# A change to a kernel

A Trainium2 kernel in Tile for eight cores. Each change is traced through the code before it is run; then its result is given, and at the end why.

## The inputs

From the reference program:

~~~python
kernel_name = 'mk_prb_d2_jaxref_r8_d37282'
~~~

The reference program's inputs, by name, type and shape, before any split over the cores:

~~~text
L0_attn_x: bfloat16 [2, 512, 256]
L0_attn_wq_idx: bfloat16 [256, 2048]
L0_attn_wk_idx: bfloat16 [256, 128]
L0_attn_w_iw: bfloat16 [256, 16]
L0_attn_wq: bfloat16 [256, 2048]
L0_attn_wk: bfloat16 [256, 128]
L0_attn_wv: bfloat16 [256, 128]
L0_attn_wo: bfloat16 [2048, 256]
L0_ffn_w_router: bfloat16 [256, 8]
L0_ffn_w_gate: bfloat16 [8, 256, 512]
L0_ffn_w_up: bfloat16 [8, 256, 512]
L0_ffn_w_down: bfloat16 [8, 512, 256]
L1_attn_A_log: bfloat16 [256, 16]
L1_attn_D_skip: bfloat16 [256]
L1_attn_W_x: bfloat16 [256, 96]
L1_attn_W_dt: bfloat16 [64, 256]
L1_attn_b_dt: bfloat16 [256]
L1_ffn_w_gate: bfloat16 [256, 1024]
L1_ffn_w_up: bfloat16 [256, 1024]
L1_ffn_w_down: bfloat16 [1024, 256]
~~~

## The kernel

This version passes the check below. Lines that stand in the diff are not repeated here, as marked.

~~~python
import numpy as np
import ml_dtypes
import concourse.bass as bass
import concourse.tile as tile
from concourse import mybir
F32 = mybir.dt.float32
BF = mybir.dt.bfloat16
H16 = mybir.dt.float16
ALU = mybir.AluOpType
ACTF = mybir.ActivationFunctionType
ALL = ("core_a", "core_b", "hbm")
GRP = [list(range(8))]
NEG = -1.0e30
def input_shard_spec():
    return {
        "L0_attn_x": ("core_a", None, None),
        "L0_ffn_w_gate": (ALL, None, None),
        "L0_ffn_w_up": (ALL, None, None),
        "L0_ffn_w_down": (ALL, None, None),
        "L1_attn_A_log": (("core_b", "hbm"), None),
        "L1_attn_W_dt": (None, ("core_b", "hbm")),
        "L1_attn_b_dt": (("core_b", "hbm"),),
    }
def _tables():
    p = np.arange(128)
    eye = np.eye(128, dtype=np.float32)
    cbf = np.concatenate([eye, NEG * eye], 1).astype(ml_dtypes.bfloat16)
    sumsel = (p[:, None] // 16 == np.arange(8)[None]).astype(np.float32)
    c16 = np.concatenate([eye, sumsel], 1).astype(np.float16)
    j, r, i = np.meshgrid(np.arange(4), np.arange(4), np.arange(32), indexing="ij")
    key = (128 * j + 4 * i + r).reshape(-1)
    mask = np.stack([(key[None] > (4 * p + rr)[:, None]) for rr in range(4)]).astype(ml_dtypes.bfloat16)
    ids = np.zeros((4, 128, 2, 2, 128), np.float16)
    for dg in range(4):
        for c in range(64):
            d = 64 * dg + c
            for th in range(2):
                ids[dg, d % 128, th, d // 128, 64 * th + c] = 1.0
    return cbf, c16, eye, mask, ids.reshape(4, 128, 512)
def kernel(tc, ins, outs):
    nc = tc.nc
    out = outs[0]
    v, s, g, t_, sy = nc.vector, nc.scalar, nc.gpsimd, nc.tensor, nc.sync
    cbf_d, c16_d, eye_d, mask_d, ids_d = [nc.inline_tensor(a, name=f"tab{i}") for i, a in enumerate(_tables())]
    from contextlib import ExitStack
    with ExitStack() as st:
# ... lines 47 to 82 stand in the diff
        mhalf = W.tile([128, 4], F32, name="mhalf")
        g.memset(mhalf[:], -0.5)
        def stats(src, mv):
            st6 = R.tile([128, 6], F32, name="st6", tag="st6")
            v.bn_stats(out=st6[:], in_=src)
            v.bn_aggr(out=mv, in_=st6[:])
        def rstd(var, n, nm):
            ve = R.tile([128, n], F32, name=nm + "e", tag=f"ve{n}")
            v.tensor_scalar(out=ve[:], in0=var, scalar1=1e-5, scalar2=None, op0=ALU.add)
            rs = R.tile([128, n], F32, name=nm + "r", tag=f"rs{n}")
            g.tensor_tensor(out=rs[:], in0=ve[:], in1=mhalf[:, 0:n], op=ALU.pow)
            return rs
        def norm(dst, src, mean, rs):
            v.tensor_scalar(out=dst, in0=src, scalar1=mean, scalar2=rs, op0=ALU.subtract, op1=ALU.mult)
        xo = A.tile([128, 256], BF, name="xo")
        v.tensor_copy(xo[:], xball[:, bass.ds(r_v, 1), :].squeeze(1))
        mv1 = A.tile([128, 2], F32, name="mv1")
        stats(xo[:], mv1[:])
        rs1 = rstd(mv1[:, 1:2], 1, "ln1")
        mvb = A.tile([128, 4, 2], F32, name="mvb")
        for r in range(4):
# ... lines 104 to 121 stand in the diff
            for r in range(4):
                t_.transpose(tq[:, r, :], xnb[:, r, k * 128:(k + 1) * 128], ident16)
            dst = xb[:, k, :].rearrange("p (j r i) -> p r j i", j=4, r=4)
            src = tq[:].rearrange("p r (j i) -> p r j i", j=4)
            if k == 0:
                s.copy(out=dst, in_=src)
            else:
                v.tensor_copy(dst, src)
        xall = A.tile([128, 8, 256], H16, name="xall")
        with tc.collective(replica_groups=GRP, shared_outs=[xall[:]], sems=1, stream="g1") as cc:
# ... lines 132 to 166 stand in the diff
        alog = W.tile([128, 8], BF, name="alog")
        dsk = W.tile([128, 2], BF, name="dsk")
# ... lines 169 to 176 stand in the diff
        iw = A.tile([128, 24], F32, name="iw")
        v.tensor_copy(iw[:], lg[:])
# ... lines 179 to 204 stand in the diff
            if h % 2 == 0:
# ... lines 206 to 214 stand in the diff
        cur = ips
        for q in range(4):
            v.max(out=m8[:, q, :], in_=cur[:])
            if q < 3:
                nxt = wk0 if q % 2 == 0 else wk1
                v.match_replace(out=nxt[:], in_to_replace=m8[:, q, :], in_values=cur[:], imm_value=-3.0e38)
                cur = nxt
# ... lines 222 to 283 stand in the diff
        ex = A.tile([128, 8], F32, name="ex")
        nmx = A.tile([128, 1], F32, name="nmx")
        v.tensor_scalar(out=nmx[:], in0=mx[:, 0:1], scalar1=-1.0, scalar2=None, op0=ALU.mult)
# ... lines 287 to 354 stand in the diff
        stats(x1[:], mv2[:])
        rs2 = rstd(mv2[:, 1:2], 1, "ln2")
        xn2 = A.tile([128, 256], H16, name="xn2")
        norm(xn2[:], x1[:], mv2[:, 0:1], rs2[:])
        tp = ps("tp2", (128, 2, 128), H16)
        for k in range(2):
            t_.transpose(tp[:, k, :], xn2[:, k * 128:(k + 1) * 128], ident16)
        xn2T = A.tile([128, 2, 128], H16, name="xn2T")
        s.copy(out=xn2T[:], in_=tp[:])
        xall2 = A.tile([128, 8, 256], H16, name="xall2")
        with tc.collective(replica_groups=GRP, shared_outs=[xall2[:]], sems=1, stream="g3") as cc:
            (sem,) = cc.sems
            inc = cc.remote_dma_broadcast_einops(xall2[:], xn2T[:].rearrange("p k t -> p (k t)"), remote_sem=sem, repeat="R p f -> S p R f")
# ... lines 368 to 378 stand in the diff
                        mm(o[:, j, :], wt[:, k, gh, j, :], xn2T[:, k, :], k == 0, k == 1)
# ... lines 380 to 386 stand in the diff
        zp = ps("zp", (128, 256))
        for th in range(2):
            for k in range(2):
                mm(zp[:].rearrange("p (t r) -> p t r", r=4), wz[:, th, k, :], xt(k, th), th + k == 0, th + k == 2)
        xs = ps("xs", (128, 256))
        for th in range(2):
            for k in range(2):
                mm(xs[:].rearrange("p (t r) -> p t r", r=4), ids[:, th, k, :], xt(k, th), th + k == 0, th + k == 2)
        az = A.tile([128, 256], F32, name="az")
# ... lines 396 to 445 stand in the diff
                mm(dr[:, th * 256:(th + 1) * 256], exd[:, 8 * th + i].rearrange("p d n -> p (d n)"), dt16[:], True, True)
            for th in range(2):
                mm(ur[:, th * 256:(th + 1) * 256], exd[:, 8 * th + i].rearrange("p d n -> p (d n)"), u16[:], True, True)
            dA = R.tile([128, 512], F32, name="dA", tag="dA")
            s.activation(dA[:], dr[:], ACTF.Exp, scale=negA[:, i:i + 1])
            dB = R.tile([128, 512], BF, name="dB", tag="dB")
            if i == 0:
                v.tensor_tensor(out=dB[:], in0=ur[:], in1=bc[:, 0, :], op=ALU.mult)
            else:
# ... lines 455 to 484 stand in the diff
~~~

## The check

Each version is built for the chip and then run in the instruction-level simulator with its race detector on. The run must end, and the outputs must be finite and agree with the reference within bounds. A version can fail by a data race, a semaphore race, a deadlock, NaN or inf, wrong values, a read of memory that it has not written, or a refusal by the build. The simulator fills memory that was never written with NaN and refuses most reads of bytes that still belong to an earlier tile. Tile gives a tile its slot at its first write; tiles of one tag take their slots in the order in which the code first writes them, while other ready work may be reordered; a deadlock over slots is found when the kernel is built. The race detector takes semaphore waits and drains, with what follows from them, as order. Queue order serves between TensorE's matmuls and transposes, except in the row-tile case below; on another engine it does not order a compute instruction's write after an earlier compute instruction's read, whatever the distance. It also counts as data races, when nothing orders them, two engines on one PSUM bank and 32-partition quadrant, reads included; two matmuls from different row tiles of one tiling mode into one bank and quadrant; and two Pool instructions in which different Q7 cores both read or both write the same 16 partitions, the cores being counted from each operand's start partition. A wait on an engine's compute instruction covers its earlier compute instructions. Most reads of SBUF or PSUM bytes last written under another tensor's name are refused, padding included.

## Change 1, to the kernel above

~~~diff
--- before.py
+++ after.py
@@ -47,36 +47,43 @@
         W = st.enter_context(tc.sbuf_pool(name="w", bufs=1))
         A = st.enter_context(tc.sbuf_pool(name="a", bufs=1))
         R = st.enter_context(tc.sbuf_pool(name="rot", bufs=4))
-        PS = st.enter_context(tc.psum_pool(name="ps", bufs=6))
+        PS = st.enter_context(tc.psum_pool(name="ps", bufs=4))
+        PM = st.enter_context(tc.psum_pool(name="pm", bufs=3))
         PA = st.enter_context(tc.psum_pool(name="pa", bufs=1))
+        st.enter_context(tc.manual_schedule())
         def ps(name, shape=(128, 512), dt=F32):
             return PS.tile(list(shape), dt, name=name, tag="mm")
+        def pm(name, shape=(128, 512), dt=F32):
+            return PM.tile(list(shape), dt, name=name, tag="mo")
         def mm(o, l, r, start, stop, **k):
             return t_.matmul(o, lhsT=l, rhs=r, start=start, stop=stop, **k)
-        r_v = v.snap(v.partition_id() % 4)
-        b4_t = t_.snap((t_.partition_id() // 4) * 4)
+        def kpn(nm):
+            return ins[nm][:, :].rearrange("(k p) n -> p k n", p=128)
         xball = W.tile([128, 4, 256], BF, name="xball")
         xsrc = ins["L0_attn_x"][0].rearrange("(p r) d -> p r d", r=4)
         sy.dma_start(out=xball[:, 0:2], in_=xsrc[:, 0:2])
         s.dma_start(out=xball[:, 2:4], in_=xsrc[:, 2:4])
+        r_v = v.snap(v.partition_id() % 4)
         eye32 = W.tile([128, 128], F32, name="eye32")
         s.dma_start(out=eye32[:], in_=eye_d[:, :])
         c16 = W.tile([128, 136], H16, name="c16")
         sy.dma_start(out=c16[:], in_=c16_d[:, :])
         wsm = W.tile([128, 2, 24], BF, name="wsm")
-        s.dma_start(out=wsm[:, :, 0:16], in_=ins["L0_attn_w_iw"][:, :].rearrange("(k p) n -> p k n", p=128))
-        s.dma_start(out=wsm[:, :, 16:24], in_=ins["L0_ffn_w_router"][:, :].rearrange("(k p) n -> p k n", p=128))
+        s.dma_start(out=wsm[:, :, 0:16], in_=kpn("L0_attn_w_iw"))
+        s.dma_start(out=wsm[:, :, 16:24], in_=kpn("L0_ffn_w_router"))
+        s.preload_act_table_set("silu_and_others")
         wqi = W.tile([128, 2, 2048], BF, name="wqi")
-        wqi_d = ins["L0_attn_wq_idx"][:, :].rearrange("(k p) n -> p k n", p=128)
+        wkk = W.tile([128, 2, 384], BF, name="wkk")
         for q in range(4):
-            sy.dma_start(out=wqi[:, :, q * 512:(q + 1) * 512], in_=wqi_d[:, :, q * 512:(q + 1) * 512])
-        wkk = W.tile([128, 2, 384], BF, name="wkk")
-        sy.dma_start(out=wkk[:, :, 0:128], in_=ins["L0_attn_wk_idx"][:, :].rearrange("(k p) n -> p k n", p=128))
+            sy.dma_start(out=wqi[:, :, q * 512:(q + 1) * 512], in_=kpn("L0_attn_wq_idx")[:, :, q * 512:(q + 1) * 512])
+            if q == 1:
+                sy.dma_start(out=wkk[:, :, 0:128], in_=kpn("L0_attn_wk_idx"))
+        cbf = W.tile([128, 256], BF, name="cbf")
+        sy.dma_start(out=cbf[:], in_=cbf_d[:, :])
         r_s = sy.partition_id() % 4
         c01 = W.tile([128, 512], BF, name="c01")
         sy.dma_start(out=c01[:], in_=mask_d[bass.ds(r_s, 1), :, :].squeeze(0))
-        cbf = W.tile([128, 256], BF, name="cbf")
-        sy.dma_start(out=cbf[:], in_=cbf_d[:, :])
+        b4_t = t_.snap((t_.partition_id() // 4) * 4)
         ident16 = c16[:, 0:128]
         identbf = cbf[:, 0:128]
         negid = cbf[:, 128:256]
@@ -104,18 +111,20 @@
             stats(xball[:, r, :], mvb[:, r, :])
         rsb = rstd(mvb[:, :, 1], 4, "lnb")
         xn32 = A.tile([128, 256], F32, name="xn32")
-        with tc.high_priority():
-            norm(xn32[:], xo[:], mv1[:, 0:1], rs1[:])
+        norm(xn32[:], xo[:], mv1[:, 0:1], rs1[:])
+        w32 = W.tile([128, 2, 24], F32, name="w32")
+        v.tensor_copy(w32[:], wsm[:])
         tp = ps("tp", (128, 2, 128))
         for k in range(2):
             t_.transpose(tp[:, k, :], xn32[:, k * 128:(k + 1) * 128], eye32[:])
         xnT = A.tile([128, 2, 128], H16, name="xnT")
         s.copy(out=xnT[:], in_=tp[:])
-        xnT32 = A.tile([128, 2, 128], F32, name="xnT32")
-        v.tensor_copy(xnT32[:], tp[:])
+        s.copy(out=wkk[0:1, 0, 128:129], in_=xnT[0:1, 0, 0:1])
         xnb = A.tile([128, 4, 256], H16, name="xnb")
         for r in range(4):
             norm(xnb[:, r, :], xball[:, r, :], mvb[:, r, 0:1], rsb[:, r:r + 1])
+        xnT32 = A.tile([128, 2, 128], F32, name="xnT32")
+        v.tensor_copy(xnT32[:], tp[:])
         xb = A.tile([128, 2, 512], H16, name="xb")
         for k in range(2):
             tq = ps("tq", (128, 4, 128), H16)
@@ -132,35 +141,24 @@
             (sem,) = cc.sems
             inc = cc.remote_dma_broadcast_einops(xall[:], xnT[:].rearrange("p k t -> p (k t)"), remote_sem=sem, repeat="R p f -> S p R f")
             cc.wait_inc(sem, inc, acquire=[xall[:]])
-        def later(t):
-            s.copy(out=t, in_=xnT[0:1, 0, 0:1])
         wq = W.tile([128, 2, 2048], BF, name="wq")
-        wq_d = ins["L0_attn_wq"][:, :].rearrange("(k p) n -> p k n", p=128)
-        later(wkk[0:1, 0, 128:129])
         for q, nm in ((1, "L0_attn_wk"), (2, "L0_attn_wv")):
-            sy.dma_start(out=wkk[:, :, q * 128:(q + 1) * 128], in_=ins[nm][:, :].rearrange("(k p) n -> p k n", p=128))
-        for q in range(2):
-            sy.dma_start(out=wq[:, :, q * 1024:(q + 1) * 1024], in_=wq_d[:, :, q * 1024:(q + 1) * 1024])
+            sy.dma_start(out=wkk[:, :, q * 128:(q + 1) * 128], in_=kpn(nm))
         wge = W.tile([128, 2, 512], BF, name="wge")
         sy.dma_start(out=wge[:], in_=ins["L0_ffn_w_gate"][0].rearrange("(k p) n -> p k n", p=128))
         wue = W.tile([128, 2, 512], BF, name="wue")
         sy.dma_start(out=wue[:], in_=ins["L0_ffn_w_up"][0].rearrange("(k p) n -> p k n", p=128))
+        for q in range(4):
+            sy.dma_start(out=wq[:, :, q * 512:(q + 1) * 512], in_=kpn("L0_attn_wq")[:, :, q * 512:(q + 1) * 512])
         wde = W.tile([128, 4, 256], BF, name="wde")
         sy.dma_start(out=wde[:], in_=ins["L0_ffn_w_down"][0].rearrange("(k p) n -> p k n", p=128))
         wo = W.tile([128, 16, 256], BF, name="wo")
-        sy.dma_start(out=wo[:], in_=ins["L0_attn_wo"][:, :].rearrange("(h p) n -> p h n", p=128))
+        for q in range(2):
+            sy.dma_start(out=wo[:, 8 * q:8 * q + 8, :], in_=ins["L0_attn_wo"][1024 * q:1024 * q + 1024, :].rearrange("(h p) n -> p h n", p=128))
         wx = W.tile([128, 2, 96], BF, name="wx")
-        sy.dma_start(out=wx[:], in_=ins["L1_attn_W_x"][:, :].rearrange("(k p) n -> p k n", p=128))
+        sy.dma_start(out=wx[:], in_=kpn("L1_attn_W_x"))
         wdt = W.tile([64, 64], BF, name="wdt")
         sy.dma_start(out=wdt[:], in_=ins["L1_attn_W_dt"][:, :])
-        wg2 = W.tile([128, 2, 1024], BF, name="wg2")
-        sy.dma_start(out=wg2[:], in_=ins["L1_ffn_w_gate"][:, :].rearrange("(k p) n -> p k n", p=128))
-        wu2 = W.tile([128, 2, 1024], BF, name="wu2")
-        sy.dma_start(out=wu2[:], in_=ins["L1_ffn_w_up"][:, :].rearrange("(k p) n -> p k n", p=128))
-        wd2 = W.tile([128, 2, 4, 256], BF, name="wd2")
-        sy.dma_start(out=wd2[:], in_=ins["L1_ffn_w_down"][:, :].rearrange("(h p j) n -> p h j n", p=128, j=4))
-        ids = W.tile([128, 2, 2, 128], H16, name="ids")
-        sy.dma_start(out=ids[:], in_=ids_d[bass.ds(r_s, 1), :, :].squeeze(0).rearrange("p (h k n) -> p h k n", h=2, k=2))
         bdt = W.tile([128, 1], BF, name="bdt")
         for q in range(2):
             sy.dma_start(out=bdt[q * 64:(q + 1) * 64, :], in_=ins["L1_attn_b_dt"][:].unsqueeze(1))
@@ -169,8 +167,32 @@
         with nc.allow_non_contiguous_dma(reason="tiny tables"):
             sy.dma_start(out=alog[:], in_=ins["L1_attn_A_log"][:, :].rearrange("(i d) n -> (d n) i", i=8))
             sy.dma_start(out=dsk[:], in_=ins["L1_attn_D_skip"][:].rearrange("(k p) -> p k", p=128))
-        w32 = W.tile([128, 2, 24], F32, name="w32")
-        v.tensor_copy(w32[:], wsm[:])
+        wg2 = W.tile([128, 2, 1024], BF, name="wg2")
+        sy.dma_start(out=wg2[:], in_=kpn("L1_ffn_w_gate"))
+        wu2 = W.tile([128, 2, 1024], BF, name="wu2")
+        sy.dma_start(out=wu2[:], in_=kpn("L1_ffn_w_up"))
+        ids = W.tile([128, 2, 2, 128], H16, name="ids")
+        sy.dma_start(out=ids[:], in_=ids_d[bass.ds(r_s, 1), :, :].squeeze(0).rearrange("p (h k n) -> p h k n", h=2, k=2))
+        wd2 = W.tile([128, 2, 4, 256], BF, name="wd2")
+        sy.dma_start(out=wd2[:], in_=ins["L1_ffn_w_down"][:, :].rearrange("(h p j) n -> p h j n", p=128, j=4))
+        def proj_mm(wt, q, nm):
+            o = ps(nm)
+            for hh in range(4):
+                h = 4 * q + hh
+                for k in range(2):
+                    mm(o[:, hh * 128:(hh + 1) * 128], wt[:, k, h * 128:(h + 1) * 128], xnT[:, k, :], k == 0, k == 1)
+            return o
+        def evac(eng, dst, src):
+            if eng == "s":
+                s.copy(out=dst, in_=src)
+            else:
+                v.tensor_copy(dst, src)
+        qiT = A.tile([128, 2048], H16, name="qiT")
+        kiT = A.tile([128, 512], H16, name="kiT")
+        def qi(q, eng):
+            o = proj_mm(wqi, q, "qi")
+            evac(eng, qiT[:, q * 512:(q + 1) * 512], o[:])
+        qi(0, "s")
         lg = PA.tile([128, 24], F32, name="lg", tag="pa0")
         for k in range(2):
             mm(lg[:], xnT32[:, k, :], w32[:, k, :], k == 0, k == 1)
@@ -179,26 +201,14 @@
         diag = A.tile([128, 16, 128], H16, name="diag")
         for h in range(16):
             g.tensor_scalar(out=diag[:, h, :], in0=ident16, scalar1=iw[:, h:h + 1], scalar2=1.0, op0=ALU.mult, op1=ALU.mult)
-        def proj(wt, dst, nm, engs):
-            for q in range(4):
-                o = ps(nm)
-                for hh in range(4):
-                    h = 4 * q + hh
-                    for k in range(2):
-                        mm(o[:, hh * 128:(hh + 1) * 128], wt[:, k, h * 128:(h + 1) * 128], xnT[:, k, :], k == 0, k == 1)
-                if engs[q] == "s":
-                    s.copy(out=dst[:, q * 512:(q + 1) * 512], in_=o[:])
-                else:
-                    v.tensor_copy(dst[:, q * 512:(q + 1) * 512], o[:])
-        qiT = A.tile([128, 2048], H16, name="qiT")
-        kiT = A.tile([128, 512], H16, name="kiT")
         o = ps("ki")
         for k in range(2):
             mm(o[:], wkk[:, k, 0:128], xb[:, k, :], k == 0, k == 1)
         s.copy(out=kiT[:], in_=o[:])
-        proj(wqi, qiT, "qi", "svsv")
+        qi(1, "v")
         ips = PA.tile([128, 512], F32, name="ips", tag="pa0")
-        for h in range(16):
+        rls = {}
+        def L(h):
             o = ps("L")
             mm(o[:], qiT[:, h * 128:(h + 1) * 128], kiT[:], True, True)
             rl = R.tile([128, 512], H16, name="rl", tag="rl")
@@ -206,9 +216,17 @@
                 s.activation(rl[:], o[:], ACTF.Relu)
             else:
                 v.tensor_scalar(out=rl[:], in0=o[:], scalar1=0.0, scalar2=None, op0=ALU.max)
-            mm(ips[:], diag[:, h, :], rl[:], h == 0, h == 15)
-            if h == 8:
-                mm(ips[:], negid, c01[:], False, False)
+            rls[h] = rl
+        L(0)
+        L(1)
+        qi(2, "s")
+        L(2)
+        qi(3, "v")
+        mm(ips[:], negid, c01[:], True, False)
+        for h in range(16):
+            mm(ips[:], diag[:, h, :], rls[h][:], False, h == 15)
+            if h + 3 < 16:
+                L(h + 3)
         m8 = A.tile([128, 4, 8], F32, name="m8")
         wk0 = A.tile([128, 512], F32, name="wk0")
         wk1 = A.tile([128, 512], F32, name="wk1")
@@ -222,62 +240,86 @@
         m01 = A.tile([128, 512], BF, name="m01")
         v.scalar_tensor_tensor(out=m01[:], in0=ips[:], scalar=m8[:, 3, 7:8], in1=c01[:], op0=ALU.is_ge, op1=ALU.is_gt)
         pT = A.tile([128, 4, 16, 128], BF, name="pT")
-        for j in range(1, 4):
-            g.memset(pT[:, j, :, 0:32 * j], 0.0)
         vaug = A.tile([128, 4, 129], BF, name="vaug")
         g.memset(vaug[:, :, 128:129], 1.0)
         kT = A.tile([128, 512], H16, name="kT")
+        qT = A.tile([128, 2048], H16, name="qT")
+        hT = A.tile([128, 4, 1024], BF, name="hT")
+        def unit(u, direct):
+            gg, ht = divmod(u, 4)
+            og = pm("eg")
+            ou = pm("eu")
+            for o, wt in ((og, wge), (ou, wue)):
+                for k in range(2):
+                    mm(o[:], wt[:, k, ht * 128:(ht + 1) * 128], xall[:, 4 * gg:4 * gg + 4, k * 128:(k + 1) * 128], k == 0, k == 1)
+            sg = R.tile([128, 512], BF, name="sg", tag="hh")
+            s.activation(sg[:], og[:], ACTF.Silu)
+            dst = hT[:, ht, gg * 512:(gg + 1) * 512]
+            if direct:
+                v.tensor_tensor(out=dst, in0=ou[:], in1=sg[:], op=ALU.mult)
+            else:
+                us = R.tile([128, 512], BF, name="eus", tag="us")
+                s.copy(out=us[:], in_=ou[:])
+                g.tensor_tensor(out=dst, in0=us[:], in1=sg[:], op=ALU.mult)
+        def qp(q, eng):
+            o = proj_mm(wq, q, "q")
+            evac(eng, qT[:, q * 512:(q + 1) * 512], o[:])
         o = ps("k")
         for k in range(2):
             mm(o[:], wkk[:, k, 128:256], xb[:, k, :], k == 0, k == 1)
         s.copy(out=kT[:], in_=o[:])
-        qT = A.tile([128, 2048], H16, name="qT")
-        proj(wq, qT, "q", "ssss")
+        for u in range(5):
+            unit(u, False)
+            if u < 4:
+                qp(u, "sssv"[u])
+        for j in range(1, 4):
+            g.memset(pT[:, j, :, 0:32 * j], 0.0)
         o = ps("v")
         for j in range(4):
             for k in range(2):
                 mm(o[:, j * 128:(j + 1) * 128], xb[:, k, j * 128:(j + 1) * 128], wkk[:, k, 256:384], k == 0, k == 1)
-        s.copy(out=vaug[:, :, 0:128], in_=o[:].rearrange("p (j d) -> p j d", j=4))
-        scale = float(128 ** -0.5)
-        HG = [4, 4, 8, 16]
-        qv = qT[:].rearrange("p (h t) -> p h t", h=16)
-        for j in range(4):
-            n = 128 - 32 * j
-            for h0 in range(0, 16, HG[j]):
-                nh = HG[j]
-                o = ps("S")
-                ov = o[:, 0:nh * n].rearrange("p (h t) -> p h t", h=nh)
-                mm(ov, kT[:, j * 128:(j + 1) * 128], qv[:, h0:h0 + nh, 32 * j:128], True, True)
-                s.activation(pT[:, j, h0:h0 + nh, 32 * j:128], ov, ACTF.Exp, scale=scale)
+        v.tensor_copy(vaug[:, :, 0:128], o[:].rearrange("p (j d) -> p j d", j=4))
         mt = ps("mt", (128, 4, 128), BF)
         for j in range(4):
             t_.transpose(mt[:, j, :], m01[:, j * 128:(j + 1) * 128], identbf)
         mT = A.tile([128, 4, 128], BF, name="mT")
         v.tensor_copy(mT[:], mt[:])
-        for h0 in (0, 8):
-            for j in range(4):
-                pv = pT[:, j, h0:h0 + 8, 32 * j:128]
-                eng = g if j == 3 else v
-                eng.tensor_tensor(out=pv, in0=pv, in1=mT[:, j, 32 * j:128].unsqueeze(1).broadcast_to([128, 8, 128 - 32 * j]), op=ALU.mult)
-        on = A.tile([128, 16, 128], BF, name="on")
-        rden = A.tile([128, 16], F32, name="rden")
-        oT = A.tile([128, 16, 128], BF, name="oT")
-        x1p = PA.tile([128, 256], F32, name="x1p", tag="pa1")
-        for h0 in range(0, 16, 3):
-            nh = min(3, 16 - h0)
-            o = ps("o", (128, 3, 129))
-            for hh in range(nh):
-                for j in range(4):
-                    mm(o[:, hh, :], pT[:, j, h0 + hh, :], vaug[:, j, :], j == 0, j == 3)
-            v.reciprocal(out=rden[:, h0:h0 + nh], in_=o[:, 0:nh, 128])
-            v.tensor_tensor(out=on[:, h0:h0 + nh, :], in0=o[:, 0:nh, 0:128], in1=rden[:, h0:h0 + nh].unsqueeze(2).broadcast_to([128, nh, 128]), op=ALU.mult)
-        for q in range(4):
-            o = ps("oT", (128, 4, 128), BF)
-            for hh in range(4):
-                t_.transpose(o[:, hh, :], on[:, 4 * q + hh, :], identbf)
-            s.copy(out=oT[:, 4 * q:4 * q + 4, :], in_=o[:])
-            for hh in range(4):
-                mm(x1p[:], oT[:, 4 * q + hh, :], wo[:, 4 * q + hh, :], q + hh == 0, False)
+        for u in range(5, 8):
+            unit(u, True)
+        s.preload_act_table_set("natural_log_exp_and_others")
+        scale = float(128 ** -0.5)
+        qv = qT[:].rearrange("p (h t) -> p h t", h=16)
+        ys = A.tile([128, 8, 256], BF, name="ys")
+        def S(j, h0, nh):
+            n = 128 - 32 * j
+            o = ps("S")
+            ov = o[:, 0:nh * n].rearrange("p (h t) -> p h t", h=nh)
+            mm(ov, kT[:, j * 128:(j + 1) * 128], qv[:, h0:h0 + nh, 32 * j:128], True, True)
+            s.activation(pT[:, j, h0:h0 + nh, 32 * j:128], ov, ACTF.Exp, scale=scale)
+        def keep(j, h0, nh, eng):
+            pv = pT[:, j, h0:h0 + nh, 32 * j:128]
+            eng.tensor_tensor(out=pv, in0=pv, in1=mT[:, j, 32 * j:128].unsqueeze(1).broadcast_to([128, nh, 128 - 32 * j]), op=ALU.mult)
+        def down(q, eng):
+            o = pm("ey", (128, 2, 256))
+            for hh in range(2):
+                Rr = 2 * q + hh
+                for ht in range(4):
+                    mm(o[:, hh, :], hT[:, ht, Rr * 128:(Rr + 1) * 128], wde[:, ht, :], ht == 0, ht == 3)
+            evac(eng, ys[:, 2 * q:2 * q + 2, :], o[:])
+        for hf_ in range(2):
+            b0 = 8 * hf_
+            S(0, b0, 4)
+            S(0, b0 + 4, 4)
+            keep(0, b0, 8, v)
+            down(2 * hf_, "v")
+            S(1, b0, 4)
+            S(1, b0 + 4, 4)
+            keep(1, b0, 8, v)
+            S(2, b0, 8)
+            keep(2, b0, 8, v)
+            down(2 * hf_ + 1, "v")
+            S(3, b0, 8)
+            keep(3, b0, 8, v)
         rt = iw[:, 16:24]
         mx = A.tile([128, 8], F32, name="mx")
         v.max(out=mx[:], in_=rt)
@@ -287,68 +329,83 @@
         s.activation(ex[:], rt, ACTF.Exp, bias=nmx[:])
         comb = A.tile([128, 8], F32, name="comb")
         csum = A.tile([128, 1], F32, name="csum")
-        v.scalar_tensor_tensor(out=comb[:], in0=rt, scalar=mx[:, 1:2], in1=ex[:], op0=ALU.is_ge, op1=ALU.mult)
-        v.tensor_reduce(out=csum[:], in_=comb[:], axis=mybir.AxisListType.X, op=ALU.add)
         crec = A.tile([128, 1], F32, name="crec")
-        v.reciprocal(out=crec[:], in_=csum[:])
-        v.tensor_scalar(out=comb[:], in0=comb[:], scalar1=crec[:], scalar2=None, op0=ALU.mult)
         dcomb = A.tile([128, 8, 128], BF, name="dcomb")
-        for e in range(8):
-            g.tensor_scalar(out=dcomb[:, e, :], in0=identbf, scalar1=comb[:, e:e + 1], scalar2=1.0, op0=ALU.mult, op1=ALU.mult)
-        hT = A.tile([128, 4, 1024], BF, name="hT")
-        ys = A.tile([128, 8, 256], BF, name="ys")
-        for gg in range(2):
-            for ht in range(4):
-                og = ps("eg")
-                ou = ps("eu")
-                for o, wt in ((og, wge), (ou, wue)):
-                    for k in range(2):
-                        mm(o[:], wt[:, k, ht * 128:(ht + 1) * 128], xall[:, 4 * gg:4 * gg + 4, k * 128:(k + 1) * 128], k == 0, k == 1)
-                sg = R.tile([128, 512], BF, name="sg", tag="hh")
-                s.activation(sg[:], og[:], ACTF.Silu)
-                v.tensor_tensor(out=hT[:, ht, gg * 512:(gg + 1) * 512], in0=ou[:], in1=sg[:], op=ALU.mult)
-            for q in range(2 * gg, 2 * gg + 2):
-                o = ps("ey", (128, 2, 256))
-                for hh in range(2):
-                    Rr = 2 * q + hh
-                    for ht in range(4):
-                        mm(o[:, hh, :], hT[:, ht, Rr * 128:(Rr + 1) * 128], wde[:, ht, :], ht == 0, ht == 3)
-                s.copy(out=ys[:, 2 * q:2 * q + 2, :], in_=o[:])
+        negA = A.tile([128, 8], F32, name="negA")
+        s.activation(negA[:], alog[:], ACTF.Exp)
         yr = A.tile([128, 8, 256], BF, name="yr")
         with tc.collective(replica_groups=GRP, shared_outs=[yr[:]], sems=1, stream="g2") as cc:
             (sem,) = cc.sems
             inc = cc.remote_dma_broadcast_einops(yr[:], ys[:], remote_sem=sem, rearrange="R p S f -> S p R f")
             cc.wait_inc(sem, inc, acquire=[yr[:]])
         exd = W.tile([128, 16, 8, 16], H16, name="exd")
+        wxr = W.tile([128, 2, 2, 8, 16], BF, name="wxr")
+        wxT = W.tile([64, 2, 128], BF, name="wxT")
+        wz = W.tile([128, 2, 2, 128], H16, name="wz")
+        bdt32 = A.tile([128, 1], F32, name="bdt32")
+        dmat = A.tile([128, 2, 256], H16, name="dmat")
+        dskf = A.tile([128, 2], F32, name="dskf")
         g.tensor_copy(exd[:], ident16.rearrange("p (i d) -> p i d", d=8).unsqueeze(3).broadcast_to([128, 16, 8, 16]))
-        wxr = W.tile([128, 2, 2, 8, 16], BF, name="wxr")
         for k in range(2):
             g.tensor_copy(wxr[:, k], wx[:, k, 64:96].rearrange("p (q n) -> p q n", q=2).unsqueeze(2).broadcast_to([128, 2, 8, 16]))
-        wxT = W.tile([64, 2, 128], BF, name="wxT")
-        o = ps("wxt", (64, 2, 128), BF)
+        o = pm("wxt", (64, 2, 128), BF)
         for k in range(2):
             t_.transpose(o[:, k, :], wx[:, k, 0:64], identbf)
         s.copy(out=wxT[:], in_=o[:])
-        wz = W.tile([128, 2, 2, 128], H16, name="wz")
         g.memset(wz[:], 0.0)
-        o = ps("wz", (128, 2, 64))
+        g.memset(dmat[:], 0.0)
+        o = pm("wz", (128, 2, 64))
         for k in range(2):
             mm(o[:, k, :], wxT[:, k, :], wdt[:], True, True)
         for th in range(2):
             s.copy(out=wz[:, th, :, 64 * th:64 * th + 64], in_=o[:])
-        negA = A.tile([128, 8], F32, name="negA")
-        s.activation(negA[:], alog[:], ACTF.Exp)
         v.tensor_scalar(out=negA[:], in0=negA[:], scalar1=-1.0, scalar2=None, op0=ALU.mult)
-        bdt32 = A.tile([128, 1], F32, name="bdt32")
         v.tensor_copy(bdt32[:], bdt[:])
-        dmat = A.tile([128, 2, 256], H16, name="dmat")
-        g.memset(dmat[:], 0.0)
-        dskf = A.tile([128, 2], F32, name="dskf")
         v.tensor_copy(dskf[:], dsk[:])
         for k in range(2):
             v.tensor_scalar(out=dmat[:, k, k * 128:(k + 1) * 128], in0=ident16, scalar1=dskf[:, k:k + 1], scalar2=None, op0=ALU.mult)
+        on = A.tile([128, 16, 128], BF, name="on")
+        rden = A.tile([128, 16], F32, name="rden")
+        oT = A.tile([128, 16, 128], BF, name="oT")
+        x1p = PA.tile([128, 256], F32, name="x1p", tag="pa0")
+        def PV(h0, nh):
+            o = ps("o", (128, 3, 129))
+            for hh in range(nh):
+                for j in range(4):
+                    mm(o[:, hh, :], pT[:, j, h0 + hh, :], vaug[:, j, :], j == 0, j == 3)
+            v.reciprocal(out=rden[:, h0:h0 + nh], in_=o[:, 0:nh, 128])
+            v.tensor_tensor(out=on[:, h0:h0 + nh, :], in0=o[:, 0:nh, 0:128], in1=rden[:, h0:h0 + nh].unsqueeze(2).broadcast_to([128, nh, 128]), op=ALU.mult)
+        def T(q):
+            o = pm("oT", (128, 4, 128), BF)
+            for hh in range(4):
+                t_.transpose(o[:, hh, :], on[:, 4 * q + hh, :], identbf)
+            s.copy(out=oT[:, 4 * q:4 * q + 4, :], in_=o[:])
+        def WO(q):
+            for hh in range(4):
+                mm(x1p[:], oT[:, 4 * q + hh, :], wo[:, 4 * q + hh, :], q + hh == 0, False)
+        PV(0, 3)
+        PV(3, 3)
+        PV(6, 2)
+        T(0)
+        PV(8, 3)
+        T(1)
+        WO(0)
+        PV(11, 3)
+        WO(1)
+        PV(14, 2)
+        v.scalar_tensor_tensor(out=comb[:], in0=rt, scalar=mx[:, 1:2], in1=ex[:], op0=ALU.is_ge, op1=ALU.mult)
+        v.tensor_reduce(out=csum[:], in_=comb[:], axis=mybir.AxisListType.X, op=ALU.add)
+        v.reciprocal(out=crec[:], in_=csum[:])
+        v.tensor_scalar(out=comb[:], in0=comb[:], scalar1=crec[:], scalar2=None, op0=ALU.mult)
         for e in range(8):
-            mm(x1p[:], dcomb[:, e, :], yr[:, e, :], False, e == 7)
+            v.tensor_scalar(out=dcomb[:, e, :], in0=identbf, scalar1=comb[:, e:e + 1], scalar2=None, op0=ALU.mult)
+        T(2)
+        T(3)
+        s.preload_act_table_set("silu_and_others")
+        WO(2)
+        for e in range(8):
+            mm(x1p[:], dcomb[:, e, :], yr[:, e, :], False, False)
+        WO(3)
         x1 = A.tile([128, 256], F32, name="x1")
         v.tensor_tensor(out=x1[:], in0=x1p[:], in1=xo[:], op=ALU.add)
         mv2 = A.tile([128, 2], F32, name="mv2")
@@ -368,11 +425,11 @@
             cc.wait_inc(sem, inc, acquire=[xall2[:]])
         wg2v = wg2[:].rearrange("p k (h q j) -> p k h j q", h=2, j=4)
         wu2v = wu2[:].rearrange("p k (h q j) -> p k h j q", h=2, j=4)
-        hf = A.tile([128, 2, 4, 128], F32, name="hf")
-        ha = A.tile([128, 2, 4, 128], F32, name="ha")
+        hf = A.tile([128, 2, 4, 128], H16, name="hf")
+        ha = A.tile([128, 2, 4, 128], H16, name="ha")
         for gh in range(2):
-            og = ps("fg", (128, 4, 128))
-            ou = ps("fu", (128, 4, 128))
+            og = pm("fg", (128, 4, 128))
+            ou = pm("fu", (128, 4, 128))
             for o, wt in ((og, wg2v), (ou, wu2v)):
                 for j in range(4):
                     for k in range(2):
@@ -380,7 +437,12 @@
             sg = R.tile([128, 4, 128], F32, name="sg2", tag="dA")
             s.activation(sg[:], og[:], ACTF.Silu)
             v.tensor_tensor(out=hf[:, gh], in0=ou[:], in1=sg[:], op=ALU.mult)
+        s.preload_act_table_set("natural_log_exp_and_others")
+        for gh in range(2):
             s.activation(ha[:, gh], hf[:, gh], ACTF.Abs)
+        M = A.tile([128, 2, 2, 128], H16, name="M")
+        N = A.tile([128, 2, 2, 128], H16, name="N")
+        hs = A.tile([128, 2, 4, 128], BF, name="hs")
         def xt(k, th=None):
             lo, hi = (0, 128) if th is None else (64 * th, 64 * th + 64)
             return xall2[:, bass.ds(b4_t, 4), k * 128 + lo:k * 128 + hi].rearrange("p r t -> p t r")
@@ -396,50 +458,31 @@
         s.activation(az[:], zp[:], ACTF.Abs, bias=bdt32[:])
         s.activation(az[:], az[:], ACTF.Exp, scale=-1.0)
         s.activation(az[:], az[:], ACTF.Ln, bias=1.0)
+        bc = A.tile([128, 2, 512], BF, name="bc")
+        bo = []
+        for q in range(2):
+            o = pm("bcr")
+            for k in range(2):
+                mm(o[:].rearrange("p (t r) -> p t r", r=4), wxr[:, k, q].rearrange("p d n -> p (d n)"), xt(k), k == 0, k == 1)
+            bo.append(o)
+        s.copy(out=bc[:, 0, :], in_=bo[0][:])
+        for gh in range(2):
+            v.tensor_tensor(out=M[:, gh], in0=ha[:, gh, 0:2, :], in1=ha[:, gh, 2:4, :], op=ALU.max)
+            v.tensor_tensor(out=N[:, gh], in0=ha[:, gh, 0:2, :], in1=ha[:, gh, 2:4, :], op=ALU.min)
         z = A.tile([128, 256], F32, name="z")
         v.tensor_scalar(out=z[:], in0=zp[:], scalar1=bdt32[:], scalar2=0.0, op0=ALU.add, op1=ALU.max)
         dt16 = A.tile([128, 256], H16, name="dt16")
         v.tensor_tensor(out=dt16[:], in0=z[:], in1=az[:], op=ALU.add)
         u16 = A.tile([128, 256], H16, name="u16")
         v.tensor_tensor(out=u16[:], in0=xs[:], in1=dt16[:], op=ALU.mult)
-        bc = A.tile([128, 2, 512], BF, name="bc")
-        for q in range(2):
-            o = ps("bcr")
-            for k in range(2):
-                mm(o[:].rearrange("p (t r) -> p t r", r=4), wxr[:, k, q].rearrange("p d n -> p (d n)"), xt(k), k == 0, k == 1)
-            s.copy(out=bc[:, q, :], in_=o[:])
-        def ffn_tail():
-            M = A.tile([128, 2, 2, 128], F32, name="M")
-            N = A.tile([128, 2, 2, 128], F32, name="N")
-            for gh in range(2):
-                v.tensor_tensor(out=M[:, gh], in0=ha[:, gh, 0:2, :], in1=ha[:, gh, 2:4, :], op=ALU.max)
-                v.tensor_tensor(out=N[:, gh], in0=ha[:, gh, 0:2, :], in1=ha[:, gh, 2:4, :], op=ALU.min)
-            v.tensor_tensor(out=M[:, :, 0, :], in0=M[:, :, 0, :], in1=M[:, :, 1, :], op=ALU.min)
-            v.tensor_tensor(out=N[:, :, 0, :], in0=N[:, :, 0, :], in1=N[:, :, 1, :], op=ALU.max)
-            v.tensor_tensor(out=M[:, :, 0, :], in0=M[:, :, 0, :], in1=N[:, :, 0, :], op=ALU.max)
-            hs = A.tile([128, 2, 4, 128], BF, name="hs")
-            for gh in range(2):
-                v.tensor_tensor(out=ha[:, gh], in0=ha[:, gh], in1=M[:, gh, 0, :].unsqueeze(1).broadcast_to([128, 4, 128]), op=ALU.is_ge)
-                g.tensor_tensor(out=hs[:, gh], in0=hf[:, gh], in1=ha[:, gh], op=ALU.mult)
-            fps = PA.tile([128, 256], F32, name="fps", tag="pa1")
-            for k in range(2):
-                mm(fps[:], xn2T[:, k, :], dmat[:, k, :], k == 0, False)
-            for gh in range(2):
-                for j in range(4):
-                    mm(fps[:], hs[:, gh, j, :], wd2[:, gh, j, :], False, gh == 1 and j == 3)
-            fo = A.tile([128, 256], BF, name="fo")
-            v.tensor_tensor(out=fo[:], in0=fps[:], in1=x1[:], op=ALU.add)
-            fall = A.tile([128, 8, 256], BF, name="fall")
-            with tc.collective(replica_groups=GRP, shared_outs=[fall[:]], sems=1, stream="g4") as cc:
-                (sem,) = cc.sems
-                inc = cc.remote_dma_broadcast_einops(fall[:], fo[:], remote_sem=sem, repeat="R p f -> S p R f")
-                cc.wait_inc(sem, inc, acquire=[fall[:]])
-            return fall
-        fall = ffn_tail()
         yp = PA.tile([128, 2, 4, 32], F32, name="yp", tag="pa0")
         fin = A.tile([128, 2, 4, 256], BF, name="fin")
-        first = True
-        for i in range(8):
+        fo = A.tile([128, 256], BF, name="fo")
+        fall = A.tile([128, 8, 256], BF, name="fall")
+        yos = [A.tile([128, 128], BF, name=f"yo{a}") for a in range(2)]
+        yalls = [A.tile([128, 8, 128], BF, name=f"yall{a}") for a in range(2)]
+        tiles = {}
+        def rep(i):
             dr = ps("dr")
             ur = ps("ur")
             for th in range(2):
@@ -455,30 +498,74 @@
                 us = R.tile([128, 512], BF, name="us", tag="us")
                 s.copy(out=us[:], in_=ur[:])
                 g.tensor_tensor(out=dB[:], in0=us[:], in1=bc[:, 0, :], op=ALU.mult)
+            tiles[i] = (dA, dB)
+        def scan(i):
+            dA, dB = tiles[i]
             hh = R.tile([128, 512], BF, name="hh", tag="hh")
             v.tensor_tensor_scan(out=hh[:], data0=dA[:], data1=dB[:], initial=0.0, op0=ALU.mult, op1=ALU.add)
+            return hh
+        def ysum(i, hh):
             hc = R.tile([128, 512], BF, name="hc", tag="hc")
             v.tensor_tensor(out=hc[:], in0=hh[:], in1=bc[:, 1, :], op=ALU.mult)
             hv = hc[:].rearrange("p (t r) -> p r t", r=4)
             a, ii = divmod(i, 4)
             for r in range(4):
-                mm(yp[:, a, r, 8 * ii:8 * ii + 8], hv[:, r, :], c16[:, 128:136], first, True, skip_group_check=True)
-                first = False
-            if ii == 3:
-                yo = A.tile([128, 128], BF, name=f"yo{a}")
-                s.copy(out=yo[:], in_=yp[:, a].rearrange("p r d -> p (r d)"))
-                yall = A.tile([128, 8, 128], BF, name=f"yall{a}")
-                with tc.collective(replica_groups=GRP, shared_outs=[yall[:]], sems=1, stream=f"g5{a}") as cc:
-                    (sem,) = cc.sems
-                    inc = cc.remote_dma_broadcast_einops(yall[:], yo[:], remote_sem=sem, repeat="R p f -> S p R f")
-                    cc.wait_inc(sem, inc, acquire=[yall[:]])
-                for b in range(2):
-                    for r in range(4):
-                        (g if a == 0 else v).tensor_tensor(
-                            out=fin[:, b, r, :].rearrange("p (g d) -> p g d", g=4)[:, :, 32 * a:32 * a + 32],
-                            in0=fall[:, 4 * b + r, :].rearrange("p (g d) -> p g d", g=4)[:, :, 32 * a:32 * a + 32],
-                            in1=yall[:, 4 * b:4 * b + 4, r * 32:(r + 1) * 32],
-                            op=ALU.add,
-                        )
-        for b in range(2):
-            sy.dma_start(out=out[b].rearrange("(p r) d -> p r d", r=4), in_=fin[:, b])
+                mm(yp[:, a, r, 8 * ii:8 * ii + 8], hv[:, r, :], c16[:, 128:136], i + r == 0, True, skip_group_check=True)
+        def send(a):
+            s.copy(out=yos[a][:], in_=yp[:, a].rearrange("p r d -> p (r d)"))
+            with tc.collective(replica_groups=GRP, shared_outs=[yalls[a][:]], sems=1, stream=f"g5{a}") as cc:
+                (sem,) = cc.sems
+                inc = cc.remote_dma_broadcast_einops(yalls[a][:], yos[a][:], remote_sem=sem, repeat="R p f -> S p R f")
+                cc.wait_inc(sem, inc, acquire=[yalls[a][:]])
+        def final(a):
+            for b in range(2):
+                v.tensor_tensor(
+                    out=fin[:, b].rearrange("p r (g d) -> p r g d", g=4)[:, :, :, 32 * a:32 * a + 32],
+                    in0=fall[:, 4 * b:4 * b + 4, :].rearrange("p r (g d) -> p r g d", g=4)[:, :, :, 32 * a:32 * a + 32],
+                    in1=yalls[a][:, 4 * b:4 * b + 4, :].rearrange("p g (r d) -> p r g d", r=4),
+                    op=ALU.add,
+                )
+                if a == 1:
+                    (sy if b == 0 else s).dma_start(out=out[b].rearrange("(p r) d -> p r d", r=4), in_=fin[:, b])
+        fps = PA.tile([128, 256], F32, name="fps", tag="pa0")
+        def ffn1():
+            v.tensor_tensor(out=M[:, :, 0, :], in0=M[:, :, 0, :], in1=M[:, :, 1, :], op=ALU.min)
+            v.tensor_tensor(out=N[:, :, 0, :], in0=N[:, :, 0, :], in1=N[:, :, 1, :], op=ALU.max)
+            v.tensor_tensor(out=M[:, :, 0, :], in0=M[:, :, 0, :], in1=N[:, :, 0, :], op=ALU.max)
+            for gh in range(2):
+                v.tensor_tensor(out=ha[:, gh], in0=ha[:, gh], in1=M[:, gh, 0, :].unsqueeze(1).broadcast_to([128, 4, 128]), op=ALU.is_ge)
+                v.tensor_tensor(out=hs[:, gh], in0=hf[:, gh], in1=ha[:, gh], op=ALU.mult)
+            for k in range(2):
+                mm(fps[:], xn2T[:, k, :], dmat[:, k, :], k == 0, False)
+            for gh in range(2):
+                for j in range(4):
+                    mm(fps[:], hs[:, gh, j, :], wd2[:, gh, j, :], False, gh == 1 and j == 3)
+        def ffn2():
+            v.tensor_tensor(out=fo[:], in0=fps[:], in1=x1[:], op=ALU.add)
+            with tc.collective(replica_groups=GRP, shared_outs=[fall[:]], sems=1, stream="g4") as cc:
+                (sem,) = cc.sems
+                inc = cc.remote_dma_broadcast_einops(fall[:], fo[:], remote_sem=sem, repeat="R p f -> S p R f")
+                cc.wait_inc(sem, inc, acquire=[fall[:]])
+        rep(0)
+        s.copy(out=bc[:, 1, :], in_=bo[1][:])
+        rep(1)
+        h0 = scan(0)
+        rep(2)
+        ysum(0, h0)
+        h1 = scan(1)
+        ffn1()
+        rep(3)
+        ysum(1, h1)
+        for i in range(2, 8):
+            hi = scan(i)
+            if i + 2 < 8:
+                rep(i + 2)
+            if i == 3:
+                ffn2()
+            ysum(i, hi)
+            if i == 5:
+                send(0)
+            if i == 7:
+                send(1)
+        final(0)
+        final(1)
~~~

### Trace

1. Hunks in order.
- Pools: PS goes from 6 to 4 slots, a new PM pool has 3, PA has 1 slot per tag, and `tc.manual_schedule()` is entered. Loads are reordered and `wkk` is split around `wqi`.
- Norm area: `w32` moves up, the one-element write into `wkk` moves up, and `xnT32` moves below the `xnb` norms.
- Weight loads: `wq` in four pieces, `wo` in two, the layer 1 weights reordered.
- Indexer: `proj_mm`, `evac`, `qi`, `L` are functions; `ips` now starts with the mask matmul.
- Attention and experts are interleaved: `unit`, `qp`, `S`, `keep`, `down`, with PM tiles under tag "mo".
- Combine: PV/T/WO are interleaved, `x1p` moves from tag "pa1" to "pa0", and `dcomb` moves to Vector.
- FFN: `hf`, `ha`, `M`, `N` become fp16; `fg`, `fu`, `bcr` use PM.
- Scan: `rep`, `scan`, `ysum`, `send`, `final`, with `ffn1`/`ffn2` placed inside the scan; `fps` moves from "pa1" to "pa0".

2. PSUM space. PS takes 4 banks and PM takes 3. PA's printed tiles, `lg`, `ips`, `x1p`, `yp` and `fps`, all carry "pa0" with bufs=1, which is 1 bank. The sum is 8, the eight banks that the Trainium skill's PSUM page gives. It fits exactly, at the price of five tiles sharing one slot in turn. Whether their lifetimes nest properly is taken up tile by tile below.

3. `lg` then `ips`. `lg` is written by two matmuls and read by `v.tensor_copy(iw[:], lg[:])`; its last printed reader is that copy. `ips` is first written by `mm(ips[:], negid, c01[:], True, False)` later on TensorE. The release waits on Vector only, and the copy depends on matmuls already issued. This handover is sound.

4. The `ips` group. The mask matmul has start True, and sixteen `diag` matmuls follow with start False, the last with stop at h = 15. The bank's bits are cleared once, so the sum contains the mask plus sixteen terms. `L` runs ahead: L(0), L(1), L(2) occupy three of four `rl` slots. At h = 0 the matmul consumes rl 0 and L(3) takes the fourth slot. At h = 1 L(4) needs rl 0's slot, whose reader is already issued. At h = 12 L(15) is the last. Head 8 needs `qi(2)`, issued before L(2); head 12 needs `qi(3)`, issued before the loop. No cycle there.

5. `x1p`. Its first write is in WO(0). `ips` was last read by the printed `m01` instruction, far earlier on Vector. WO(0) to WO(3) and the `dcomb` matmuls form one group: start at q + hh = 0. The final stop: `WO(3)` has stop False throughout, so no matmul closes the group with stop True. On the chip the skill says `last_mm` has no observable effect. The values are complete when `x1` reads them; whether the builder or simulator objects to an open group is not printed. This remains a small doubt, not a finding.

6. PM in `unit` and the FFN. Each unit takes two of three slots, `og` and `ou`. Unit 1's `eg` takes slot 3 and its `eu` waits for unit 0's `og`, read by the Silu of unit 0, which depends only on earlier matmuls. The `fg`/`fu` pairs rotate alike. `bo` holds two `bcr` tiles at once: `bo[0]` is read at once and `bo[1]` after `rep(0)`, and `rep` uses PS, not PM. Nothing blocks.

7. PS in the scan prologue. `zp` and `xs` occupy two slots; `z` and `u16` read them before `rep(0)`. Each `rep` takes `dr` and `ur`, two of four slots, freed by ScalarE or Vector reads that come with it. `dA` and `dB` are live for i, i+1 and i+2, three of four. These rotate.

8. New names: `w32` is written from `wsm` after both loads into it; `wkk` column 128 is written by ScalarE and then overwritten by the DMA for q = 1, under the same tile's tracking. `ys` is filled by `down(0)` to `down(3)` before g2. `fall` is written by g4 in `ffn2` before `final(0)`. The operands of `final` are SBUF bf16 on Vector. `g.tensor_tensor` in `unit` reads `us` and `sg`, both SBUF, so Pool does not touch PSUM. No growth in SBUF is large, since `hf`, `ha`, `M`, `N` shrink.

9. `yp` after `x1p`. `x1p`'s reader is the `x1` addition, long before. `yp` takes the slot at its first write, in `ysum(0, h0)`: `mm(yp[:, a, r, 8 * ii:8 * ii + 8], ..., i + r == 0, True, ...)`. It is written again in every `ysum` up to i = 7 and read by `s.copy(out=yos[a][:], in_=yp[:, a]...)` in `send(0)` at i = 5 and `send(1)` at i = 7. Its release therefore depends on `ysum(7)` and `send(1)`.

10. `fps` asks for the same slot: `fps = PA.tile([128, 256], F32, name="fps", tag="pa0")`. Its first write is in `ffn1`: `mm(fps[:], xn2T[:, k, :], dmat[:, k, :], k == 0, False)`. The traced order is rep(0), rep(1), scan(0), rep(2), ysum(0), scan(1), ffn1(), rep(3), ysum(1), and so on. At `ffn1` the single "pa0" slot belongs to `yp`. The `fps` matmul must wait until `send(1)` has read `yp`. That read needs the matmuls of `ysum(1)` to `ysum(7)`, which stand behind the `fps` matmul on TensorE.

11. Could the order be loosened? Were the engines free to run `ysum(1)` to `ysum(7)` and `send(1)` ahead of the work on `fps` in `ffn1` and `ffn2`, the wait could be met, because no scan step reads `fps`; only `fo`, `fall` and `final` follow from it. But `st.enter_context(tc.manual_schedule())` is now entered over the whole kernel, so instructions keep the written order. `ffn2` at i = 3 also puts `fo`, a Vector read of `fps`, ahead of the `hc` product of `ysum(3)`, which reinforces the circle on a second engine. In the older code `fps` used "pa1" and the tail ran before `yp`, so no such circle existed.

12. Weighing. The slot circle in steps 9 to 11 holds for every core and is met while the kernel is built, before any value could go wrong. The doubt over an open `x1p` group ranks below it. The forecast is a deadlock over the single "pa0" slot between `yp` and `fps`, with the residual risk lying in how strictly the manual schedule keeps written order.

Verdict before the run: it deadlocks (chance of passing: 4 in 100).

### Result

The version deadlocked.

~~~text
concourse.bass_interp.DeadlockException: Deadlock detected!
Tile fps_946 (needed by I-999, InstMatmult from kernel.py::59) is waiting for a slot of tag 'pa0' of pool 'pa' (bufs=1); all of that tag's slots are held by yp_938.
If the tiles on a line above must be live at the same time, raise bufs= for their tag or give some of them another tag.
Core 0, ins I-1000, InstMatmult from kernel.py::59 deadlocked waiting for instruction I-999, InstMatmult from kernel.py::59 to start in instruction I-1000
Core 0, ins I-1001, InstMatmult from kernel.py::59 deadlocked waiting for instruction I-1000, InstMatmult from kernel.py::59 to start in instruction I-1001
Core 0, ins I-1011, InstMatmult from kernel.py::59 deadlocked waiting for instruction I-1008, InstMatmult from kernels/t
~~~

## Trying a fix

Step 10 found it: `fps_946` is step 10's `fps`, and `yp_938` holds the one `pa0` slot; I-999 is its waiting matmul, while I-1000 and I-1001 queue behind. The last line is cut. `fps` needs an idle bank, and step 5's group needs its stop.

~~~diff
--- before.py
+++ after.py
@@ -383,5 +383,5 @@
         def WO(q):
             for hh in range(4):
-                mm(x1p[:], oT[:, 4 * q + hh, :], wo[:, 4 * q + hh, :], q + hh == 0, False)
+                mm(x1p[:], oT[:, 4 * q + hh, :], wo[:, 4 * q + hh, :], q + hh == 0, q + hh == 6)
         PV(0, 3)
         PV(3, 3)
@@ -528,5 +528,5 @@
                 if a == 1:
                     (sy if b == 0 else s).dma_start(out=out[b].rearrange("(p r) d -> p r d", r=4), in_=fin[:, b])
-        fps = PA.tile([128, 256], F32, name="fps", tag="pa0")
+        fps = pm("fps", (128, 256))
         def ffn1():
             v.tensor_tensor(out=M[:, :, 0, :], in0=M[:, :, 0, :], in1=M[:, :, 1, :], op=ALU.min)
~~~

The last printed PM tiles before `fps` are the `fg`/`fu` pairs and two `bcr`. `fps` follows them in the three-slot rotation and takes the second `fu` slot, whose reader `hf` comes earlier. No printed scan line uses PM, and the bank total stays 4 + 3 + 1 = 8. The sum q + hh is 6 only at the last matmul of WO(3). The residual risk is a race or wrong values, perhaps from the fp16 ties, that the build failure hid. Chance of passing: 77 in 100.

The patched version passed the check.

The run confirms that the patch cures the slot deadlock, though not on a chip, where it was not run; `fps` keeps its place in the scan, and one PM bank is held until `ffn2`. "needs its stop" is not shown: no run tested that hunk alone. "No printed scan line uses PM" is false: `s.copy(out=bc[:, 1, :], in_=bo[1][:])`, after `rep(0)`, reads a PM tile, but it comes before `ffn1()`.

## Why change 1 failed

The deciding rule is that a tag with `bufs=1` serves one live tile at a time. It comes from how Tile gives out slots, as the check describes and the message bears out; the order of the uses comes from the code. The rule alone only makes `fps` wait. The wait becomes a deadlock because the last read of `yp`, in `send(1)`, needs matmuls that stand behind the waiting one. Before the change, `fps` had the tag "pa1", and `fall = ffn_tail()` had its matmuls written before those on `yp`.

On a chip. The build stops while the instructions are being ordered, so no program exists and nothing reaches a chip.

The trace in hindsight. The forecast of a deadlock was right, by the right cause: steps 9 and 10 decided it, pairing the life of `yp` with the first write of `fps`. Step 11 rested on a guess that `tc.manual_schedule()` keeps written order. The message bears it out: `ffn1` writes ten matmuls in a row on `fps`, I-999 to I-1008, and I-1011, the first matmul of `rep(3)`, which does not touch `fps`, waits for I-1008.

Two small slips changed nothing. Step 1 says that `wkk` is split around `wqi`, but its loads were separate before; the diff moves the first of them in between the `wqi` loads. Step 8 lists `w32`, `wkk`, `ys` and `fall` under "New names", but the version before the change has all four.

Step 5's doubt, "no matmul closes the group with stop True", is a correct reading. The patched version does not have it: `q + hh == 6` is true only for q = 3, hh = 3, the last matmul of WO(3). The failing build stopped on the slot, and the patched version changed both lines, so neither run shows whether the open group alone would be refused.

To carry over. When a change moves a tile to a tag with `bufs=1`, or moves its work inside the life of another tile of that tag, list each tile's first write and last use in written order. Where instructions keep that order, check that no tile's first write stands ahead of work that the last use of the tile holding the slot needs. Where ready work may be reordered, such an order can still build if that work does not depend on the waiting write. With more slots the same check applies to all the tiles that hold them, and it fails only if all of that tag's slots stay held.
